# A change to a kernel

A Trainium2 kernel in raw Bass. Each change is traced through the code before it is run; then its result is given, and at the end why.

## The inputs

From the reference program:

~~~python
kernel_name = 'mk_macaron_d1_jaxref_r4_fd6251'
_drawn_inputs = setup_inputs
def setup_inputs(seed: int=0):
    np.random.seed(seed)
    _w = jnp.asarray
    def _L0_attn_setup():
        import jax, jax.numpy as jnp
        import numpy as np
        D_MODEL = 512
        N_HEADS = 16
        SEQ_LEN = 512
        BATCH = 2
        BIAS_MAX = 8.0
        def alibi_bias(n_heads, seq_len, dtype):
            pos = jnp.arange(1 - seq_len, 1, dtype=dtype)
            m = jnp.arange(1, n_heads + 1, dtype=dtype) * (BIAS_MAX / n_heads)
            slopes = 1.0 / 2.0 ** m
            return pos[None, :] * slopes[:, None]
        key = jax.random.key(seed)
        k1, k2, k3 = jax.random.split(key, 3)
        s = 1.0 / np.sqrt(D_MODEL)
        x = jax.random.normal(k1, (BATCH, SEQ_LEN, D_MODEL), dtype=jnp.float32)
        Wqkv = jax.random.normal(k2, (3 * D_MODEL, D_MODEL), dtype=jnp.float32) * s
        b_qkv = jnp.zeros((3 * D_MODEL,), dtype=jnp.float32)
        Wout = jax.random.normal(k3, (D_MODEL, D_MODEL), dtype=jnp.float32) * s
        b_out = jnp.zeros((D_MODEL,), dtype=jnp.float32)
        return {'x': x, 'Wqkv': Wqkv, 'b_qkv': b_qkv, 'Wout': Wout, 'b_out': b_out}
    _L0_attn_in = _L0_attn_setup()
    def _L0_ffn_setup():
        import jax, jax.numpy as jnp
        import numpy as np
        B, S, H, I, E, K = (4, 1024, 512, 256, 32, 4)
        key = jax.random.key(seed)
        k1, k2, k3, k4, k5, k6 = jax.random.split(key, 6)
        hidden_states = jax.random.normal(k1, (B, S, H), dtype=jnp.float32)
        topk_idx = jax.random.randint(k2, (B * S, K), 0, E)
        w = jax.random.uniform(k3, (B * S, K), dtype=jnp.float32)
        topk_weight = w / jnp.sum(w, axis=-1, keepdims=True)
        scale = 0.02
        gate_weight = jax.random.normal(k4, (E, I, H), dtype=jnp.float32) * scale
        up_weight = jax.random.normal(k5, (E, I, H), dtype=jnp.float32) * scale
        down_weight = jax.random.normal(k6, (E, H, I), dtype=jnp.float32) * scale
        return {'hidden_states': hidden_states, 'gate_weight': gate_weight, 'up_weight': up_weight, 'down_weight': down_weight, 'topk_idx': topk_idx, 'topk_weight': topk_weight}
    _L0_ffn_in = _L0_ffn_setup()
    _d = {'L0_attn_x': _L0_attn_in['x'], 'L0_attn_Wqkv': _L0_attn_in['Wqkv'], 'L0_attn_b_qkv': _L0_attn_in['b_qkv'], 'L0_attn_Wout': _L0_attn_in['Wout'], 'L0_attn_b_out': _L0_attn_in['b_out'], 'L0_ffn_gate_weight': _L0_ffn_in['gate_weight'], 'L0_ffn_up_weight': _L0_ffn_in['up_weight'], 'L0_ffn_down_weight': _L0_ffn_in['down_weight'], 'L0_ffn_topk_idx': _L0_ffn_in['topk_idx'], 'L0_ffn_topk_weight': _L0_ffn_in['topk_weight']}
    _x0 = _d['L0_attn_x']
    _d['L0_attn_x'] = jax.random.normal(jax.random.fold_in(jax.random.key(seed), 1), (8, 512, 512), dtype=_x0.dtype)
    del _x0
    return _d
def setup_inputs(seed=0):
    import zlib
    import numpy as np
    out = dict(_drawn_inputs(seed))
    spreads = {'L0_attn_b_qkv': (0.0, 0.1), 'L0_attn_b_out': (0.0, 0.1)}
    factors = {'L0_ffn_gate_weight': 3.013,
     'L0_ffn_up_weight': 2.941,
     'L0_ffn_down_weight': 2.949,
     'L0_ffn_topk_weight': 6.257}
    for name, (base, spread) in spreads.items():
        noise = np.random.default_rng([zlib.crc32(name.encode()), seed]).standard_normal(out[name].shape)
        drawn = base * np.exp(spread * noise) if base else spread * noise
        out[name] = jnp.asarray(drawn.astype(out[name].dtype))
    for name, factor in factors.items():
        out[name] = (out[name] * factor).astype(out[name].dtype)
    return out
~~~

## The kernel

This version passes the check below. Parts that the changes do not touch are left out, as marked.

~~~python
from contextlib import ExitStack
import concourse.bass as bass
from concourse import mybir
P = 128
ALU = mybir.AluOpType
ACT = mybir.ActivationFunctionType
AX = mybir.AxisListType
F32 = mybir.dt.float32
F32R = mybir.dt.float32r
BF16 = mybir.dt.bfloat16
I32 = mybir.dt.int32
T, D, E, K, I = 4096, 512, 32, 4, 256
B, S, H, HD = 8, 512, 16, 32
# ... lines 14 to 19 left out
WROW = DC * 2 * I + IC * D
# ... lines 21 to 28 left out
def ds(start, size):
    return bass.ds(start, size)
def raw(ap):
    return ap.bitcast(F32)
class Chain:
    def __init__(self, eng, sem, base=0, per=0, turn=0):
        self.eng, self.sem, self.at, self.n = eng, sem, base + turn * per, 0
    def step(self, instruction):
        instruction.then_inc(self.sem, 1)
        self.n += 1
        self.eng.wait_ge(self.sem, self.at + self.n)
def below(b, n):
    return isinstance(b, int) and b < n
def moments(v, spare, st, k):
    v.sem_inc(spare, 1)
    return v.bn_aggr(st[:, k, 6:8], st[:, k, 0:6])
def inverse_deviation(g, spare, done, turn, st, rstd):
    g.sem_inc(spare, 1)
# ... lines 47 to 49 left out
def route(nc, tb, const_d, idx_d, x_d, xn_d):
    with ExitStack() as c:
        sb = lambda name, shape, dt=F32: c.enter_context(nc.sbuf_tensor(f"r_{name}", shape, dt))
        sem = lambda name: c.enter_context(nc.semaphore(f"r_{name}"))
# ... lines 54 to 59 left out
        prev, ends, nblk, first, last, off = (small[:, n, :] for n in range(6))
# ... lines 61 to 68 left out
        xt, xo = sb("xt", [P, 4, D]), sb("xo", [P, 4, D])
# ... lines 70 to 72 left out
        s_in, s_v, s_cnt, s_pre = sem("in"), sem("v"), sem("cnt"), sem("pre")
        s_pos, s_eq, s_valp, s_valc = sem("pos"), sem("eq"), sem("valp"), sem("valc")
        s_mm, s_ln, s_spare, s_spare_g = sem("mm"), sem("ln"), sem("spare"), sem("spare_g")
        s_stat, s_mom, s_rstd = sem("stat"), sem("mom"), sem("rstd")
        s_x = [sem(f"x{k}") for k in range(4)]
        s_o = [sem(f"o{k}") for k in range(4)]
# ... lines 79 to 81 left out
        with nc.Block() as block:
            @block.sync
            def _(sp):
                sp.dma_start(cst[:, :], const_d).then_inc(s_in, 16)
                sp.dma_start(idx[:, :], idx_d).then_inc(s_in, 16)
                for k in range(4):
                    sp.dma_start(xt[:, k, :], x_d[k * P:(k + 1) * P, :]).then_inc(s_x[k], 16)
                with sp.Fori(0, NT // 4 - 1) as i:
                    for k in range(4):
                        sp.wait_ge(s_ln, i * 4 + (k + 1))
                        sp.dma_start(xn_d[ds((i * 4 + k) * P, P), :], xo[:, k, :]).then_inc(s_o[k], 16)
                        sp.dma_start(xt[:, k, :], x_d[ds((i * 4 + 4 + k) * P, P), :]).then_inc(s_x[k], 16)
# ... lines 94 to 100 left out
            def _(v):
# ... lines 102 to 119 left out
                ch.step(v.tensor_tensor_scan(last, nblk, nblk, 0.0, ALU.add, ALU.max))
                ch.step(v.tensor_tensor(first, last, nblk, ALU.subtract))
                ch.step(v.tensor_scalar(first, first, float(P), -1.0, ALU.mult, ALU.add))
                ch.step(v.tensor_tensor(first, first, prev, ALU.subtract))
                ch.step(v.tensor_tensor(off, first, ps_cnt[:, 0, :], ALU.add))
# ... lines 125 to 133 left out
                with v.Fori(0, NCH // 2) as i:
                    for h in range(2):
                        q = i * 2 + h
                        v.wait_ge(s_mm, q + 1)
                        v.tensor_tensor(eqp[:, h, :, :],
                                        posf[:, 0, ds(q * CH, CH)].unsqueeze(2).to_broadcast([P, CH, P]),
                                        row(P).unsqueeze(1).to_broadcast([P, CH, P]), ALU.is_equal)
                        v.tensor_tensor(eqc[:, h, :, :],
                                        posf[:, 1, ds(q * CH, CH)].unsqueeze(2).to_broadcast([P, CH, NB]),
                                        row(NB).unsqueeze(1).to_broadcast([P, CH, NB]),
                                        ALU.is_equal).then_inc(s_eq, 1)
                with v.Fori(0, NT // 4) as i:
                    for k in range(4):
                        v.wait_ge(s_x[k], i * 16 + 16)
                        mom = v.bn_stats(st[:, k, 0:6], xt[:, k, :])
# ... lines 149 to 154 left out
                    for k in range(4):
                        v.wait_ge(s_o[k], i * 16)
                        v.tensor_scalar(xo[:, k, :], xt[:, k, :], st[:, k, 6:7], rstd[:, 0, k:k + 1],
# ... lines 158 to 165 left out
                ch.step(v.tensor_tensor(ended[:, :, :], last[0:1, :].unsqueeze(1).to_broadcast([1, NB + 2, E]),
# ... lines 167 to 193 left out
            def _(g):
                with g.Fori(0, NCH // 2) as i:
                    for h in range(2):
                        q = i * 2 + h
                        g.wait_ge(s_eq, q + 1)
                        g.tensor_tensor(val[:, h, :, 0, :], eqc[:, h, :, :],
                                        cst[:, ds(q * CH + (C_ROW + 1), CH)].unsqueeze(2).to_broadcast([P, CH, NB]),
                                        ALU.mult).then_inc(s_valc, 1)
                with g.Fori(0, NT // 4) as i:
                    g.wait_ge(s_mom, i + 1)
                    inverse_deviation(g, s_spare_g, s_rstd, i, st, rstd)
            @block.tensor
            def _(pe):
                pe.sem_inc(s_mm, 2)
# ... lines 208 to 211 left out
                def place(q, h, first, last):
                    pe.wait_ge(s_valp, q + 1)
                    pe.wait_ge(s_valc, q + 1)
                    for j in range(CH):
                        mm = pe.matmul(ps_pair[:, :, :].rearrange("p a n -> p (a n)"), eqp[:, h, j, :],
                                       val[:, h, j, :, :].rearrange("p a n -> p (a n)"),
                                       start=(first and j == 0), stop=(last and j == CH - 1),
# ... lines 219 to 227 left out
def moe(nc, tb, name, w_d, xn_d, y_d):
    with ExitStack() as c:
        sb = lambda n, shape, dt=F32: c.enter_context(nc.sbuf_tensor(f"{name}_{n}", shape, dt))
        ps = lambda n: c.enter_context(nc.psum_tensor(f"{name}_{n}", [P, 2, 512], F32))
        sem = lambda n: c.enter_context(nc.semaphore(f"{name}_{n}"))
# ... lines 233 to 242 left out
        s_raw = [sem(f"raw{j}") for j in range(2)]
        s_gat = [sem(f"gat{j}") for j in range(2)]
        s_sca = [sem(f"sca{j}") for j in range(2)]
        s_wh, s_wl = sem("wh"), sem("wl")
        s_zero, s_it, s_ip, s_spare = sem("zero"), sem("it"), sem("ip"), sem("spare")
        s_spare_a, s_spare_v = sem("spare_a"), sem("spare_v")
        s_xt, s_xh, s_xl = sem("xt"), sem("xh"), sem("xl")
        s_gu, s_sg, s_hm = sem("gu"), sem("sg"), sem("hm")
        s_ht, s_hh, s_hl = sem("ht"), sem("hh"), sem("hl")
        s_dn, s_ob = sem("dn"), sem("ob")
# ... lines 253 to 255 left out
        def entry(eng, which, b):
            top = (E - 1, SLOT0 + 2 * WROW, SLOT0 + 2 * WROW)[which]
            return eng.value_load(blk[0:1, which, ds(b, 1)], min_val=0, max_val=top)
        with nc.Block() as block:
            @block.sync
            def _(sp):
                def load(b, j):
# ... lines 263 to 265 left out
                    with sp.If(new > 0):
                        sp.dma_start(wraw[j][:, :], w_d[ds(e * P, P), :]).then_inc(s_raw[j], 16)
                    with sp.Else():
                        sp.sem_inc(s_raw[j], 16)
# ... lines 270 to 276 left out
            def _(g):
                def gather(b, j):
                    if not below(b, 2):
                        g.wait_ge(s_xt, b - 1)
                    g.tensor_copy(it[:, j:j + 1], tb["tok"][:, ds(b, 1)]).then_inc(s_it, 1)
                    g.wait_ge(s_it, b + 1)
                    g.sem_inc(s_spare, 1)
                    g.indirect_dma_start(xg[:, j, :], None, xn_d, bass.IndirectOffsetOnAxis(it[:, j:j + 1], 0),
                                         bounds_check=tok_max, oob_is_err=False).then_inc(s_gat[j], 16)
                def scatter(b, j):
                    g.wait_ge(s_ob, b + 1)
                    g.tensor_copy(ip[:, j:j + 1], tb["pair"][:, ds(b, 1)]).then_inc(s_ip, 1)
                    g.wait_ge(s_ip, b + 1)
                    g.sem_inc(s_spare, 1)
# ... lines 291 to 309 left out
            def _(pe):
# ... lines 311 to 317 left out
                def gate_up(b, j):
                    at = pe.snap(slot[j], min_val=0, max_val=SLOT0 + 2 * WROW)
# ... lines 320 to 323 left out
                    for k in range(DC):
                        cols = ds(at + k * 2 * I, 2 * I)
# ... lines 326 to 329 left out
                def down(b, j):
                    at = pe.snap(slot[j], min_val=0, max_val=SLOT0 + 2 * WROW)
# ... lines 332 to 334 left out
                    for k in range(IC):
                        cols = ds(at + (GU + k * D), D)
# ... lines 337 to 347 left out
                slot = [pe.alloc_register(f"{name}_slot{j}") for j in range(2)]
                def find_slot(b, j):
                    pe.reg_load(slot[j], blk[0:1, 2, ds(b, 1)])
                def turn(b, j, last=False):
                    gate_up(b, j)
                    if not last:
# ... lines 354 to 356 left out
                    if not last:
# ... lines 358 to 367 left out
                turn(NB - 1, 1, last=True)
                down(NB - 1, 1)
            @block.scalar
            def _(a):
                def weights_high(b, j, new):
# ... lines 373 to 375 left out
                    a.sem_inc(s_spare_a, 1)
                    with a.If(new > 0):
                        a.activation(wh[:, ds(new, WROW)], wraw[j][:, :], ACT.Copy).then_inc(s_wh, 1)
# ... lines 379 to 426 left out
            def _(v):
                def weights_low(b, j, new):
                    v.wait_ge(s_wh, b + 1)
                    v.sem_inc(s_spare_v, 1)
                    with v.If(new > 0):
                        v.tensor_tensor(wl[:, ds(new, WROW)], wraw[j][:, :], wh[:, ds(new, WROW)].bitcast(F32),
# ... lines 433 to 455 left out
                    if ahead:
                        weights_low(b + 2, j, new)
                weights_low(0, 0, entry(v, 1, 0))
                weights_low(1, 1, entry(v, 1, 1))
                rows_low(0, 0)
                turn(0, 0)
                turn(1, 1)
                with v.Fori(1, NB // 2 - 1) as i:
                    for j in range(2):
                        turn(i * 2 + j, j)
                turn(NB - 2, 0, ahead=False)
                turn(NB - 1, 1, ahead=False)
def attend(nc, tb, d):
    NG, HG, TB = H // 4, 4, S // P
# ... lines 470 to 475 stand in the diff
        for g in range(NG):
            if not (last and g >= 2):
                found += [("q", g), ("k", g)]
            if g == 1 and not last:
                found += [("x", t) for t in range(TB)]
            if g == 3 and not last:
                found += [("v", t) for t in range(TB)]
            if not (last and g == 3):
                found += [("m", g)]
            if g == 3:
                found += [("o", t) for t in range(TB)]
        return found
    FIRST = [("x", t) for t in range(TB)] + [("q", 0), ("k", 0), ("q", 1), ("k", 1), ("m", 0)]
# ... lines 489 to 492 left out
    class Bank:
        def __init__(self, b):
            self.b = b
            self.first = b is None
            self.order = FIRST if self.first else uses(isinstance(b, int))
            self.base = 0 if self.first else b * NU + N0
        def number(self, name, i):
            return self.base + self.order.index((name, i))
        def bank(self, name, i):
            return (self.order.index((name, i)) + (0 if self.first else N0)) % 2
        def reads(self, n):
            acts = sum(x == "v" for x, _ in self.order[:max(n, 0)])
            vecs = max(n, 0) - acts
            if self.first:
# ... lines 507 to 510 left out
        def freed(self, name, i):
            return self.reads(self.order.index((name, i)) - 1)
        def read(self, name, i):
            return self.reads(self.order.index((name, i)) + 1)
    with ExitStack() as c:
        sb = lambda n, shape, dt=F32: c.enter_context(nc.sbuf_tensor(f"a_{n}", shape, dt))
        ps = lambda n, shape: c.enter_context(nc.psum_tensor(f"a_{n}", shape, F32))
        sem = lambda n: c.enter_context(nc.semaphore(f"a_{n}"))
# ... lines 519 to 525 left out
        stq, stk = sb("stq", [KROWS, 2 * HG, S], F32R), sb("stk", [KROWS, 2 * HG, S], F32R)
        qk3 = sb("qk3", [P, 2, 3, S], F32R)
        biases = sb("biases", [34, 2, S], F32R)
        bias_r, brow = biases[0:H, :, :], biases[32:34, :, :]
        y4 = sb("y4", [P, RY, D])
        xt = sb("xt", [P, TB, D])
        xn = sb("xn", [P, 2, D])
        free = sb("free", [P, 1])
        xth, xtl = sb("xth", [P, DC, S], F32R), sb("xtl", [P, DC, S], F32R)
# ... lines 535 to 539 left out
        pt = [sb("pt0", [P, HG, S]), sb("pt1", [P, HG, S - P])]
        ct = sb("ct", [P, S])
        cth, ctl = sb("cth", [P, DC, S], F32R), sb("ctl", [P, DC, S], F32R)
        x2 = sb("x2", [P, TB, D])
        st, rstd = sb("st", [P, 2, 4, 8]), sb("rstd", [P, 2, 2, 4])
        s_spare_v, s_spare_g, s_spare_s = sem("spare_v"), sem("spare_g"), sem("spare_s")
        with ExitStack() as c1:
            bias, ones_r = xt[0:H, 0, :], qk3[0:H, 0, 0, :]
            rows, rows_l, ones = xt[32:33, 1:3, :], xth[32:33, 0:2, :], xt[32:34, 0, 0:P]
# ... lines 549 to 553 left out
            with nc.Block() as block:
                @block.sync
                def _(sp):
# ... lines 557 to 562 left out
                    for row in (0, 1):
                        for st_, at in ((stq, 3 * HD), (stk, 3 * HD + 2)):
                            sp.dma_start(raw(st_[at + row:at + row + 1, :, :]),
# ... lines 566 to 599 left out
                    g.tensor_copy(bias_r[:, 0, :], bias).then_inc(s_c, 1)
                    g.wait_ge(s_c, 3)
                    g.tensor_tensor(bias_r[:, 1, :], bias, bias_r[:, 0, :].bitcast(F32), ALU.subtract)
                    g.tensor_copy(masks[:, :, :], cst[:, C_ID:C_ID + 3 * P].rearrange("p (m n) -> p m n", m=3))
                    g.tensor_scalar(wk[:, :], wk[:, :], 0.5, None, ALU.mult)
                    g.memset(rstd[:, :, 1, :], -0.5)
        psa, psb, psw = ps("psa", [P, 2, S]), ps("psb", [P, 2, S]), ps("psw", [P, 2, S])
        psc, pss = ps("psc", [P, S]), ps("pss", [P, S])
        s_y = [sem(f"y{r}") for r in range(RY)]
        s_xin, s_acc, s_x1o = sem("xin"), sem("acc"), sem("x1o")
        s_st, s_mom, s_rd, s_xn = sem("st"), sem("mom"), sem("rd"), sem("xn")
        s_w, s_wfa, s_wfd = sem("w"), sem("wfa"), sem("wfd")
        s_xh, s_qc, s_qh, s_stk = sem("xh"), sem("qc"), sem("qh"), sem("stk")
        s_a, s_am, s_mh, s_mr = sem("a"), sem("am"), sem("mh"), sem("mr")
# ... lines 614 to 620 stand in the diff
            def _(sp):
                def load_x(b):
                    if not (whole(b) and b == 0):
# ... lines 624 to 631 stand in the diff
                def load_rows(b, some):
                    for m in some:
                        k, t, r = m // TB, m % TB, m % RY
                        if not (whole(b) and b == 0 and m < RY):
                            sp.wait_ge(s_acc, b * NY + (m - RY + 1))
                        sp.sem_inc(s_spare_s, 1)
                        sp.dma_start(y4[:, r, :], d["y"][ds((b * S + t * P) * K, P * K), :].rearrange(
                            "(p k) n -> p k n", k=K)[:, k, :]).then_inc(s_y[r], 16)
                def store_x1(b):
                    sp.wait_ge(s_acc, b * NY + NY)
                    sp.sem_inc(s_spare_s, 1)
                    sp.dma_start(d["x1"][ds(b * S, S), :].rearrange("(t p) n -> p t n", p=P), xt[:, :, :]
                                 ).then_inc(s_x1o, 16)
                def stacks(u, g4):
                    slot = (g4 % 2) * HG
                    sp.wait_ge(s_qh, u + 1)
                    if not below(u, 2):
                        sp.wait_ge(s_b, u * 16 - 16)
                    for j in range(HG):
                        rows = slice(j * HD, (j + 1) * HD)
                        for n, to in enumerate((stq, stk)):
                            sp.dma_start(raw(to[0:3 * HD, slot + j, :]), raw(qk3[rows, n, :, :])).then_inc(s_stk, 16)
# ... lines 654 to 672 stand in the diff
                    sp.dma_start(x2[:, :, :], d["x1"][ds(b * S, S), :].rearrange("(t p) n -> p t n", p=P)
                                 ).then_inc(s_xr, 16)
                def batch(b):
                    last = whole(b)
                    for g in range(NG):
                        if g == 0 and not last:
                            load_rows(b + 1, range(RY))
                            load_x(b + 1)
                            load_rows(b + 1, range(RY, NY // 2))
                        if g == 1 and not last:
                            load_rows(b + 1, range(NY // 2 + RY, NY))
                        if not (last and g >= 2):
                            stacks(b * NG + (g + 2), (g + 2) % NG)
                        if g == 0 and not last:
                            load_rows(b + 1, range(NY // 2, NY // 2 + RY))
                        if g == 1 and not last:
# ... lines 689 to 695 stand in the diff
                stacks(0, 0)
                stacks(1, 1)
# ... lines 698 to 705 stand in the diff
                    g.wait_ge(mom, b + 1)
                    inverse_deviation(g, s_spare_g, rd, b, st[:, which, :, :], rstd[:, which, :, :])
# ... lines 708 to 730 stand in the diff
                    acts, vecs = bk.freed(name, i)
                    for s, n in ((s_wfa, acts), (s_wfd, vecs)):
                        if not (bk.first and n == 0):
                            pe.wait_ge(s, n)
                    return psw[:, bk.bank(name, i), :]
                def product(out, lhs, rhs, chunks, begun=False):
                    for k in chunks:
                        for n, (p, q) in enumerate(((0, 0), (0, 1), (1, 0))):
                            mm = pe.matmul(out, lhs[p](k), rhs[q](k), start=(k == 0 and n == 0 and not begun),
                                           stop=(k == DC - 1 and n == 2))
                    return mm
                def biased(out, which, lhs, rhs):
                    pe.matmul(out, ones2, brow[:, which, :], start=True, stop=False)
                    return product(out, lhs, rhs, range(DC), begun=True)
                def turn_x(bk, nb, t):
                    out = take(bk, "x", t)
                    pe.wait_ge(s_xn, nb * TB + (t + 1))
                    for k in range(DC):
                        mm = pe.transpose(out[:, k * P:(k + 1) * P], xn[:, t % 2, k * P:(k + 1) * P], ident)
                    mm.then_inc(s_w, 1)
                def project(out, g4, n, chunks):
# ... lines 752 to 760 stand in the diff
                        out = psa[:, t % 2, 0:(t + 1) * P]
                        pe.matmul(out, stq[0:3 * HD + 2, h, t * P:(t + 1) * P], stk[0:3 * HD + 2, h, 0:(t + 1) * P],
                                  start=True, stop=False)
                        pe.matmul(psa[:, t % 2, t * P:(t + 1) * P], masks[:, 0, :], masks[:, 1, :],
                                  start=False, stop=True).then_inc(s_a, 1)
                def turn_maxima(bk, u, i, slot):
                    out = take(bk, "m", i)
                    pe.wait_ge(s_am, u * 16 + 16)
                    pe.transpose(out[0:HG * TB, 0:P], mx[:, slot, :], ident).then_inc(s_w, 1)
                def values(bk, tiles):
                    for t in tiles:
                        out = take(bk, "v", t)
                        biased(out, 0, [lambda k, x=x: x[:, k, t * P:(t + 1) * P] for x in (xth, xtl)],
                               [lambda k, w=w: w[:, k, 2 * D:3 * D] for w in wqkv]).then_inc(s_w, 1)
                def output(bk, b):
                    pe.wait_ge(s_ch, b * NG + NG)
                    for t in range(TB):
                        out = take(bk, "o", t)
                        biased(out, 1, [lambda k, x=x: x[:, k, t * P:(t + 1) * P] for x in (cth, ctl)],
                               [lambda k, w=w: w[:, k, :] for w in wout]).then_inc(s_w, 1)
                def context(u, g, kt, part):
                    if part == 0:
                        pe.wait_ge(s_e, u * 16 + (kt * HG + HG + 1))
                        if kt == 0 and not below(u, 1):
                            pe.wait_ge(s_ct, u)
                    for j in range(HG):
                        at = (g * HG + j) * HD
                        mm = pe.matmul((psc, pss)[part][j * HD:(j + 1) * HD, kt * P:S],
                                       cst[:, C_ONE:C_ONE + HD] if part else vt[:, kt, at:at + HD],
                                       pt[kt % 2][:, j, 0:S - kt * P], start=(kt == 0), stop=(kt == TB - 1),
# ... lines 791 to 797 stand in the diff
                        pe.wait_ge(s_wfa, b * TB + TB)
                    for kt in range(TB):
                        for j in range(HG):
                            n, h = kt * HG + j, (g % 2) * HG + j
                            pe.wait_ge(s_e, u * 16 + n)
                            out = psb[:, n % 2, 0:S - kt * P]
                            pe.matmul(out, stk[:, h, kt * P:(kt + 1) * P], stq[:, h, kt * P:S],
                                      start=True, stop=False)
                            pe.matmul(psb[:, n % 2, 0:P], masks[:, 0, :], masks[:, 2, :],
                                      start=False, stop=True).then_inc(s_b, 1)
                            if kt == 0 and qk_on:
                                if j == 0:
                                    k_out = take(bk, "k", g)
                                mm = project(k_out, (g + 2) % NG, 1, (j,))
                                if j == HG - 1:
# ... lines 813 to 818 stand in the diff
                    last, bk = whole(b), Bank(b)
                    for g in range(NG):
                        u = b * NG + g
                        qk_on, a_on = not (last and g >= 2), not (last and g == 3)
                        if qk_on:
                            out = take(bk, "q", g)
# ... lines 825 to 837 stand in the diff
                                    values(bk, (2 + j,))
                            if g == 1 and not last:
                                turn_x(bk, b + 1, TB - 1)
                            turn_maxima(bk, u + 1, g, (g + 1) % 2)
                    output(bk, b)
                bk = Bank(None)
                pe.sem_inc(s_pv, 1)
                for t in range(TB):
                    turn_x(bk, 0, t)
                pe.wait_ge(s_wfd, TB)
                for g in range(2):
                    for n, name in enumerate("qk"):
# ... lines 850 to 856 stand in the diff
                    batch(b)
                batch(B - 1)
            @block.scalar
            def _(a):
                def high(bk, u, i, g4, n):
                    name = "qk"[n]
                    a.wait_ge(s_w, bk.number(name, i) + 1)
                    if not below(u, 1):
                        a.wait_ge(s_stk, u * STK)
                    a.activation(qk3[:, n, 0:2 + n:1 + n, :],
                                 psw[:, bk.bank(name, i), :].unsqueeze(1).to_broadcast([P, 2, S]), ACT.Identity,
                                 bias=bqk[:, n * DC + g4:n * DC + g4 + 1]).then_inc(s_qc, 1)
                def rows_high(bk, b):
                    for t in range(TB):
# ... lines 871 to 878 left out
                def probabilities(u, kt):
                    for j in range(HG):
# ... lines 881 to 884 left out
                        a.activation(pt[kt % 2][:, j, 0:S - kt * P], psb[:, n % 2, 0:S - kt * P],
                                     ACT.Exp).then_inc(s_e, 1)
                def maxima(u, slot):
                    a.wait_ge(s_mh, u * 2 + 2)
                    for r, m in enumerate((mh, ml)):
                        at = 3 * HD + 2 + r
                        a.dma_start(raw(stq[at:at + 1, slot * HG:(slot + 1) * HG, :].rearrange(
                            "a h (t q) -> a (h t) q", q=P)), raw(m[:, :])).then_inc(s_mr, 16)
                def batch(b):
                    last, bk = whole(b), Bank(b)
                    for g in range(NG):
                        u = b * NG + g
                        for kt in range(TB):
                            if kt in (0, 2) and not (last and g >= 2):
                                high(bk, u + 2, g, (g + 2) % NG, kt // 2)
                            probabilities(u, kt)
                        if g == 1 and not last:
                            rows_high(bk, b + 1)
                        if g == 3 and not last:
                            values(bk)
                        if not (last and g == 3):
                            maxima(u + 1, (g + 1) % 2)
                bk = Bank(None)
                a.sem_inc(s_e, 1)
# ... lines 909 to 914 left out
                with a.Fori(0, B - 1) as b:
                    batch(b)
                batch(B - 1)
            @block.vector
            def _(v):
                def sums(b, some):
                    for m in some:
# ... lines 922 to 927 left out
                        v.scalar_tensor_tensor(xt[:, t, :], y4[:, r, :], wk[:, ds(b * NY + (t * K + k), 1)],
                                               xt[:, t, :], ALU.mult, ALU.add).then_inc(s_acc, 1)
                def means(b):
                    v.wait_ge(s_acc, b * NY + NY)
                    for t in range(TB):
                        ins = v.bn_stats(st[:, 0, t, 0:6], xt[:, t, :])
                    ins.then_inc(s_st, 1)
                    v.wait_ge(s_st, b + 1)
                    for t in range(TB):
                        ins = moments(v, s_spare_v, st[:, 0, :, :], t)
                    ins.then_inc(s_mom, 1)
                def normed(out, src, which, t):
                    return v.tensor_scalar(out, src, st[:, which, t, 6:7], rstd[:, which, 0, t:t + 1],
                                           ALU.subtract, ALU.mult)
                def row(bk, b, t):
                    if t == 0:
# ... lines 944 to 949 stand in the diff
                    at = slice(t * P, (t + 1) * P)
                    v.tensor_tensor(xtl[:, :, at], psw[:, bk.bank("x", t), :].rearrange("p (k n) -> p k n", k=DC),
                                    xth[:, :, at].bitcast(F32), ALU.subtract).then_inc(s_wfd, 1)
                def low(bk, u, i, g4, n):
                    v.wait_ge(s_qc, u * 2 + (n + 1))
                    v.scalar_tensor_tensor(qk3[:, n, 2 - n, :], psw[:, bk.bank("qk"[n], i), :],
                                           bqk[:, n * DC + g4:n * DC + g4 + 1], qk3[:, n, 0, :].bitcast(F32),
                                           ALU.add, ALU.subtract).then_inc(s_wfd, 1)
                    if n:
                        v.memset(free[:, :], 0.0).then_inc(s_qh, 1)
                def maxima(u, slot, j):
                    for t in range(TB):
                        n = j * TB + t
                        v.wait_ge(s_a, u * 16 + (n + 1))
                        v.tensor_reduce(mx[:, slot, n:n + 1], psa[:, t % 2, 0:(t + 1) * P], AX.X,
# ... lines 965 to 976 left out
                def normalise(u):
                    v.wait_ge(s_pv, u * 4 + 5)
                    if not below(u, 1):
                        v.wait_ge(s_ch, u)
                    v.reciprocal(ct[:, :], pss[:, :]).then_inc(s_rs, 1)
                    v.wait_ge(s_rs, u + 1)
                    v.tensor_tensor(ct[:, :], psc[:, :], ct[:, :], ALU.mult).then_inc(s_ct, 1)
                def output(bk, b):
                    v.wait_ge(s_xr, b * 16 + 16)
                    for t in range(TB + 1):
                        if t < TB:
                            v.wait_ge(s_w, bk.number("o", t) + 1)
                            v.tensor_tensor(x2[:, t, :], psw[:, bk.bank("o", t), :], x2[:, t, :],
                                            ALU.add).then_inc(s_wfd, 1)
                        if t:
                            v.wait_ge(s_wfd, bk.read("o", t - 1)[1])
                            ins = v.bn_stats(st[:, 1, t - 1, 0:6], x2[:, t - 1, :])
                    ins.then_inc(s_x2, 1)
                    v.wait_ge(s_x2, b + 1)
# ... lines 996 to 1009 stand in the diff
                        u = b * NG + g
                        for n in range(2):
                            if not (last and g >= 2):
                                low(bk, u + 2, g, (g + 2) % NG, n)
                            if g < 2 and not last:
                                at = (2 * g + n) * RY
# ... lines 1016 to 1025 stand in the diff
                                        row_low(bk, b + 1, j - 2)
                                    row(bk, b + 1, j)
                            if g == 1 and not last:
                                for t in (2, 3):
                                    row_low(bk, b + 1, t)
                            negated(bk, u + 1, g)
                        if g < 3:
                            normalise(u)
                    output(bk, b)
                bk = Bank(None)
                sums(0, range(NY))
                means(0)
                for t in range(TB + 2):
                    if t >= 2:
# ... lines 1040 to 1048 left out
                with v.Fori(0, B - 1) as b:
                    batch(b)
                batch(B - 1)
def final(nc, tb, d, out_d):
    with ExitStack() as c:
        sb = lambda n, shape, dt=F32: c.enter_context(nc.sbuf_tensor(f"z_{n}", shape, dt))
        sem = lambda n: c.enter_context(nc.semaphore(f"z_{n}"))
        R = 4
        y4, xt = sb("y4", [P, R, K, D]), sb("xt", [P, R, D])
        wk = sb("wk", [P, NT * K])
        s_w, s_w2 = sem("w"), sem("w2")
        s_in = [sem(f"in{r}") for r in range(R)]
        s_out = [sem(f"out{r}") for r in range(R)]
        s_done = [sem(f"done{r}") for r in range(R)]
        s_acc_v, s_acc_g, s_scaled, s_spare_s = sem("acc_v"), sem("acc_g"), sem("scaled"), sem("spare_s")
        with nc.Block() as block:
            @block.sync
            def _(sp):
                sp.dma_start(wk[:, :], d["wk"]).then_inc(s_w, 16)
                def load(i, r):
                    t = i * R + r
                    sp.dma_start(y4[:, r, :, :], d["y"][ds(t * (P * K), P * K), :].rearrange(
                        "(p k) n -> p k n", k=K)).then_inc(s_in[r], 16)
                    sp.dma_start(xt[:, r, :], d["x2"][ds(t * P, P), :]).then_inc(s_in[r], 16)
                def store(i, r):
                    sp.wait_ge(s_done[r], i + 1)
                    sp.sem_inc(s_spare_s, 1)
                    sp.dma_start(out_d[ds((i * R + r) * P, P), :], xt[:, r, :]).then_inc(s_out[r], 16)
                for r in range(R):
                    load(0, r)
                with sp.Fori(0, NT // R - 1) as i:
                    for r in range(R):
                        store(i, r)
                        sp.wait_ge(s_out[r], i * 16 + 16)
                        sp.sem_inc(s_spare_s, 1)
# ... lines 1084 to 1089 left out
            def _(v):
# ... lines 1091 to 1093 left out
                with v.Fori(0, NT // R) as i:
                    for m, r in enumerate(range(0, R, 2)):
                        t, at = i * R + r, i * (R // 2 * (K - 1)) + m * (K - 1)
                        v.wait_ge(s_in[r], i * 32 + 32)
                        for k in range(K):
                            if k:
                                v.wait_ge(s_acc_v, at + k)
                            v.scalar_tensor_tensor(xt[:, r, :], y4[:, r, k, :], wk[:, ds(t * K + k, 1)],
                                                   xt[:, r, :], ALU.mult, ALU.add).then_inc(
                                                       s_acc_v if k < K - 1 else s_done[r], 1)
            @block.scalar
            def _(a):
                a.wait_ge(s_w2, 1)
                with a.Fori(0, NT // R) as i:
                    for r in range(1, R, 2):
                        t = i * R + r
                        a.wait_ge(s_in[r], i * 32 + 32)
                        for k in range(K):
                            ins = a.activation(y4[:, r, k, :], y4[:, r, k, :], ACT.Copy,
                                               scale=wk[:, ds(t * K + k, 1)])
                        ins.then_inc(s_scaled, 1)
            @block.gpsimd
            def _(g):
                with g.Fori(0, NT // R) as i:
                    for m, r in enumerate(range(1, R, 2)):
                        at = i * (R // 2 * (K - 1)) + m * (K - 1)
                        g.wait_ge(s_scaled, i * (R // 2) + (m + 1))
                        for k in range(K):
                            if k:
                                g.wait_ge(s_acc_g, at + k)
                            g.tensor_tensor(xt[:, r, :], xt[:, r, :], y4[:, r, k, :], ALU.add).then_inc(
                                s_acc_g if k < K - 1 else s_done[r], 1)
def macaron(nc, x, idx, wk, w, wqkv, bqk, bvo, wout, const, bias, out):
    with ExitStack() as c:
        sb = lambda n, shape, dt=F32: c.enter_context(nc.sbuf_tensor(n, shape, dt))
# ... lines 1129 to 1132 left out
        hbm = lambda n, shape: nc.dram_tensor(n, shape, F32, kind="Internal").ap()
        xn = hbm("xn_rows", (T, D))
        y = hbm("y_rows", (NP, D))
        d = {"x": x, "y": y, "wk": wk, "wqkv": wqkv, "bqk": bqk, "bvo": bvo, "wout": wout,
             "bias": bias, "x1": hbm("x1_rows", (T, D)), "x2": hbm("x2_rows", (T, D)), "xn": xn}
        route(nc, tb, const, idx, x, xn)
        moe(nc, tb, "f1", w, xn, y)
        attend(nc, tb, d)
        moe(nc, tb, "f2", w, xn, y)
# ... lines 1142 to 1153 left out
def alibi():
# ... lines 1155 to 1157 left out
    return (np.arange(1 - S, 1, dtype=np.float32)[None, :] * slopes[:, None]).astype(np.float32)
def kernel(L0_attn_x, L0_attn_Wqkv, L0_attn_b_qkv, L0_attn_Wout, L0_attn_b_out, L0_ffn_gate_weight,
# ... lines 1160 to 1188 left out
    return r.results[0]["out"].reshape(B, S, D)
~~~

## The check

Each version is built for the chip and then run in the instruction-level simulator with its race detector on. The run must end, and the outputs must be finite and agree with the reference within bounds. A version can fail by a data race, a semaphore race, a deadlock, NaN or inf, wrong values, a read of memory that it has not written, or a refusal by the build. The simulator fills memory that was never written with NaN and refuses most reads of bytes that still belong to an earlier tile.

## Change 1, to the kernel above

~~~diff
--- before.py
+++ after.py
@@ -470,6 +470,7 @@
     CQ = 3 * D
     STK = 16 * (2 * HG + 2)
     SCALE = float(HD) ** -0.5
+    A_AT = range(8, 16)
     RY, NY = 4, TB * K
     def uses(last):
         found = []
@@ -614,7 +615,8 @@
         s_b, s_e, s_pv = sem("b"), sem("e"), sem("pv")
         s_rs, s_ct, s_cc, s_ch = sem("rs"), sem("ct"), sem("cc"), sem("ch")
         s_xr, s_x2, s_x2o = sem("xr"), sem("x2"), sem("x2o")
-        s_mom2, s_rd2, s_n2, s_n2o = sem("mom2"), sem("rd2"), sem("n2"), sem("n2o")
+        s_mom2, s_rd2, s_n2 = sem("mom2"), sem("rd2"), sem("n2")
+        s_n2o = [sem(f"n2o{r}") for r in range(2)]
         whole = lambda b: isinstance(b, int)
         with nc.Block() as block:
             @block.sync
@@ -624,8 +626,6 @@
                         sp.wait_ge(s_xn, b * TB)
                         sp.sem_inc(s_spare_s, 1)
                         sp.wait_ge(s_x1o, b * 16)
-                        sp.sem_inc(s_spare_s, 1)
-                        sp.wait_ge(s_n2o, b * 16 - 16)
                     sp.sem_inc(s_spare_s, 1)
                     sp.dma_start(xt[:, :, :], d["x"][ds(b * S, S), :].rearrange("(t p) n -> p t n", p=P)
                                  ).then_inc(s_xin, 16)
@@ -654,19 +654,11 @@
                     for r in range(2):
                         sp.dma_start(raw(stk[3 * HD + r:3 * HD + r + 1, slot:slot + HG, :]),
                                      raw(bias_r[g4 * HG:(g4 + 1) * HG, r, :])).then_inc(s_stk, 16)
-                def outputs(b):
-                    at = ds(b * S, S)
-                    sp.wait_ge(s_x2, b + 1)
-                    sp.sem_inc(s_spare_s, 1)
-                    sp.dma_start(d["x2"][at, :].rearrange("(t p) n -> p t n", p=P), x2[:, :, :]).then_inc(s_x2o, 16)
-                    sp.wait_ge(s_n2, b + 1)
-                    sp.sem_inc(s_spare_s, 1)
-                    sp.dma_start(d["xn"][at, :].rearrange("(t p) n -> p t n", p=P), xt[:, :, :]).then_inc(s_n2o, 16)
                 def residual(b):
                     if not (whole(b) and b == 0):
                         sp.wait_ge(s_x2o, b * 16)
                         sp.sem_inc(s_spare_s, 1)
-                        sp.wait_ge(s_n2, b)
+                        sp.wait_ge(s_n2, b * TB)
                         sp.sem_inc(s_spare_s, 1)
                     sp.wait_ge(s_x1o, b * 16 + 16)
                     sp.sem_inc(s_spare_s, 1)
@@ -689,7 +681,6 @@
                             store_x1(b + 1)
                         if g == 1:
                             residual(b)
-                    outputs(b)
                 load_x(0)
                 load_rows(0, range(NY))
                 store_x1(0)
@@ -698,8 +689,6 @@
                 with sp.Fori(0, B - 1) as b:
                     batch(b)
                 batch(B - 1)
-                sp.wait_ge(s_x2o, 16 * B)
-                sp.wait_ge(s_n2o, 16 * B)
             @block.gpsimd
             def _(g):
                 def inverse(b, which, mom, rd):
@@ -708,23 +697,37 @@
                 def split_context(b, g4):
                     u = b * NG + g4
                     g.wait_ge(s_ct, u + 1)
+                    g.sem_inc(s_spare_g, 1)
                     g.wait_ge(s_w, b * NU + N0)
                     g.sem_inc(s_spare_g, 1)
                     g.tensor_copy(cth[:, g4, :], ct[:, :]).then_inc(s_cc, 1)
                     g.wait_ge(s_cc, u + 1)
                     g.tensor_tensor(ctl[:, g4, :], ct[:, :], cth[:, g4, :].bitcast(F32),
                                     ALU.subtract).then_inc(s_ch, 1)
+                def outputs(b):
+                    at = ds(b * S, S)
+                    g.wait_ge(s_x2, b + 1)
+                    g.sem_inc(s_spare_g, 1)
+                    g.dma_start(d["x2"][at, :].rearrange("(t p) n -> p t n", p=P), x2[:, :, :]).then_inc(s_x2o, 16)
+                    inverse(b, 1, s_mom2, s_rd2)
+                    for t in range(TB):
+                        g.wait_ge(s_n2, b * TB + (t + 1))
+                        g.sem_inc(s_spare_g, 1)
+                        g.dma_start(d["xn"][ds(b * S + t * P, P), :], xn[:, t % 2, :]).then_inc(s_n2o[t % 2], 16)
                 def batch(b):
                     last = whole(b)
                     for g4 in range(NG):
                         if g4 == 1 and not last:
                             inverse(b + 1, 0, s_mom, s_rd)
                         split_context(b, g4)
-                    inverse(b, 1, s_mom2, s_rd2)
+                    outputs(b)
                 inverse(0, 0, s_mom, s_rd)
                 with g.Fori(0, B - 1) as b:
                     batch(b)
                 batch(B - 1)
+                g.wait_ge(s_x2o, 16 * B)
+                for r in range(2):
+                    g.wait_ge(s_n2o[r], 32 * B)
             @block.tensor
             def _(pe):
                 def take(bk, name, i):
@@ -752,9 +755,9 @@
                     cols = slice(n * D + g4 * P, n * D + (g4 + 1) * P)
                     return product(out, [lambda k, w=w: w[:, k, cols] for w in wqkv],
                                    [lambda k, x=x: x[:, k, :] for x in (xth, xtl)], chunks)
-                def scores_row(u, slot, j):
+                def scores_row(u, slot, j, *tiles):
                     h = slot * HG + j
-                    for t in range(TB):
+                    for t in tiles:
                         n = j * TB + t
                         if not (below(u, 1) and n < 2):
                             pe.wait_ge(s_am, u * 16 + (n - 1))
@@ -791,7 +794,7 @@
                                        skip_group_check=True)
                     if part == 1:
                         mm.then_inc(s_pv, 1)
-                def attention(bk, b, g, qk_on):
+                def attention(bk, b, g, qk_on, a_on):
                     u = b * NG + g
                     pe.wait_ge(s_mr, u * 32 + 32)
                     if g == 0:
@@ -813,6 +816,11 @@
                                     mm.then_inc(s_w, 1)
                             if kt and j % 2:
                                 context(u, g, kt - 1, j // 2)
+                            if a_on and n in A_AT:
+                                if n == A_AT[0]:
+                                    pe.wait_ge(s_stk, u * STK + 2 * STK)
+                                i = A_AT.index(n)
+                                scores_row(u + 1, (g + 1) % 2, i // TB, i % TB)
                     for part in (0, 1):
                         context(u, g, TB - 1, part)
                 def batch(b):
@@ -825,13 +833,13 @@
                             if g == 2:
                                 pe.wait_ge(s_wfd, bk.read("x", TB - 1)[1])
                             project(out, (g + 2) % NG, 0, range(DC)).then_inc(s_w, 1)
-                        attention(bk, b, g, qk_on)
+                        attention(bk, b, g, qk_on, a_on)
                         if a_on:
-                            pe.wait_ge(s_stk, u * STK + 2 * STK)
                             if g == 3:
                                 values(bk, (0, 1))
                             for j in range(HG):
-                                scores_row(u + 1, (g + 1) % 2, j)
+                                scores_row(u + 1, (g + 1) % 2, j,
+                                           *[t for t in range(TB) if j * TB + t >= len(A_AT)])
                                 if g == 1 and j and not last:
                                     turn_x(bk, b + 1, j - 1)
                                 if g == 3 and j < 2:
@@ -850,7 +858,7 @@
                         project(take(bk, name, g), g, n, range(DC)).then_inc(s_w, 1)
                 pe.wait_ge(s_stk, STK)
                 for j in range(HG):
-                    scores_row(0, 0, j)
+                    scores_row(0, 0, j, *range(TB))
                 turn_maxima(bk, 0, 0, 0)
                 values(bk, range(TB))
                 with pe.Fori(0, B - 1) as b:
@@ -944,6 +952,8 @@
                         v.wait_ge(s_rd, b * 2 + 2)
                     if t >= 2:
                         v.wait_ge(s_w, bk.number("x", t - 2) + 1)
+                    elif not bk.first:
+                        v.wait_ge(s_n2o[t], b * 32 - 32)
                     normed(xn[:, t % 2, :], xt[:, t, :], 0, t).then_inc(s_xn, 1)
                 def row_low(bk, b, t):
                     v.wait_ge(s_xh, b * TB + (t + 1))
@@ -996,14 +1006,13 @@
                     for t in range(TB):
                         ins = moments(v, s_spare_v, st[:, 1, :, :], t)
                     ins.then_inc(s_mom2, 1)
-                    if whole(b):
-                        v.wait_ge(s_n2o, (B - 1) * 16)
-                    else:
-                        v.wait_ge(s_x1o, b * 16 + 32)
                     v.wait_ge(s_rd2, b * 2 + 2)
                     for t in range(TB):
-                        ins = normed(xt[:, t, :], x2[:, t, :], 1, t)
-                    ins.then_inc(s_n2, 1)
+                        if t >= 2:
+                            v.wait_ge(s_n2o[t % 2], b * 32 + 16)
+                        elif whole(b):
+                            v.wait_ge(s_n2o[t], b * 32)
+                        normed(xn[:, t % 2, :], x2[:, t, :], 1, t).then_inc(s_n2, 1)
                 def batch(b):
                     last, bk = whole(b), Bank(b)
                     for g in range(NG):
@@ -1016,10 +1025,12 @@
                                 sums(b + 1, range(at, at + RY))
                         if g == 1 and not last:
                             means(b + 1)
-                        if g == 3:
+                        if last and g == 3:
                             normalise(u)
-                        if not (last and g == 3):
+                        else:
                             for j in range(HG):
+                                if g == 3 and j == len(A_AT) // TB:
+                                    normalise(u)
                                 maxima(u + 1, (g + 1) % 2, j)
                                 if g == 1 and not last:
                                     if j >= 2:
~~~

### Trace

1. Hunks in order.
 - New `A_AT = range(8, 16)`.
 - `s_n2o` becomes a pair of semaphores indexed by `xn` slot.
 - `load_x` loses its `s_n2o` wait.
 - `outputs` leaves sync; `residual` waits `s_n2, b * TB`; the final sync waits go.
 - gpsimd gains `outputs`, with DMAs from `x2` and `xn`, a spare increment in `split_context`, and the final waits.
 - `scores_row` takes tiles. `attention` issues eight of them into `psa` at n = 8..15, after a moved `s_stk` wait.
 - vector `row` waits `s_n2o[t]`; `output` writes `xn[:, t % 2, :]` instead of `xt`, with `s_n2` per tile; `normalise` at g = 3 moves inside the maxima loop.

2. `load_x` without `s_n2o`. Who still uses `xt`? Its readers are `normed(... xt[:, t, :], 0, t)`, counted by `s_xn`, and the x1 store. Its other writer, the second norm, now goes to `xn`. For batch nb, `s_xn >= 4*nb` and `s_x1o >= 16*nb` cover all earlier batches. The removed vector wait `s_x1o, b * 16 + 32` protected `xt` from that same departed write. Nothing is left uncovered.

3. `xn` inside `output(b)`, b = 0. Tile 0 writes slot 0 and `s_n2` becomes 1; gpsimd waits 0*4+1 and issues a DMA adding 16 to `s_n2o[0]`. Tile 1 does the same in slot 1. Tile 2 waits `s_n2o[0] >= 16`, so the first DMA has landed; the second DMA on that semaphore is issued only after `s_n2 >= 3`, which follows that wait. Two DMAs on one semaphore are therefore never in flight together, which the Trainium skill's DMA page warns about. After the batch each semaphore holds 32. At b = 3 the tile 2 wait is 112 = 96 + 16. Final: `32 * B` = 256 = 8 batches x 2 x 16. The counts agree.

4. Does tile 0 or 1 of `output(b)` overwrite rows still wanted by a transpose or a DMA? In a looped batch, `row(bk, b + 1, t)` at g = 1 used the same slots. Before it, `s_n2o[t] >= (b+1)*32 - 32` = 32*b drains all earlier stores. PE's reads of rows 2 and 3 end before `row_low` for t = 2, 3, which waits `s_xh`; that count comes from the scalar copy of the transposed tile, behind `s_w`. Vector passes both before leaving g = 1. In the last batch no `row` runs, and `elif whole(b): v.wait_ge(s_n2o[t], b * 32)` waits 224 = 7*32. Ordered on both paths.

5. Does `row` overwrite `xn` early? First call: `bk.first`, no prior DMA. b = 0 loop trip: parameter 1 gives a wait of 0, and indeed no store exists. b = 1: 32, both stores of batch 0. For t >= 2 the wait on `s_w` of `x, t-2` remains. Closed for every trip.

6. `x2`. gpsimd stores it after `s_x2 >= b+1`, raised after the last `bn_stats`, which itself waited `bk.read("o", t - 1)[1]`. Vector's `normed` only reads `x2` beside the store. `residual(b)` overwrites it after `s_x2o >= 16*b` and `s_n2 >= 4*b`, meaning all four norms of batch b-1. The factor TB matches the new increment per tile.

7. gpsimd against vector in `output`: vector raises `s_x2`, then `s_mom2`, then waits `s_rd2`. gpsimd waits `s_x2`, issues the store, runs `inverse`, then waits `s_n2`. Vector's tile 2 wait needs only a DMA whose `s_n2` is already raised. No cycle. The next `inverse(b + 1, 0, ...)` lies at g4 = 1, ahead of vector's `row`, as before.

8. The early scores: are the operands ready at n = 8? The wait is `(u+2)*STK`, the completion of stacks(u+1), which sync issues one g earlier, after `s_b >= 16*u`, so after attention u-1. Could stacks(u+2) fill that count? They need `s_qh`, which descends from `high(u+2)`, and that waits `s_stk >= (u+2)*STK` itself. They also wait for `s_b` of all of attention u. The scores read rows 0:98 of the other slot, while scalar's maxima DMAs write rows 98 and 99. Safe.

9. `psa` banks. At n = 8, tile 0 of u+1 waits `s_am >= (u+1)*16 - 1`; n = 9 waits (u+1)*16; both were met by the maxima of u before `turn_maxima`. At n = 10 the wait is (u+1)*16 + 1, vector's first reduction of bank 0. At n = 15, i = 7, the wait is (u+1)*16 + 6. Each waits for the previous reader of its own bank. The open groups in `psc` and `pss` are other tensors, and the projection into `psw` finishes at n = 3.

10. Can vector reach those maxima while PE stands at n = 10? It first runs `low` for q (projected before attention) and for k (finished at n = 3; scalar's `high` at kt = 2 precedes `probabilities(u, 2)` and needs only tiles up to 7). At g = 0, sums 0..7 need rows that sync loads before stacks(u+2). At g = 1, rows 8..11 are loaded after attention of g = 0, and rows 12..15 before the g = 1 stacks. `means` follows. `row(0)` after j = 0 needs `s_rd`, which depends on `s_ct` of g = 0. None needs PE past n = 9 of the present attention.

11. g = 1, j = 2: `row(2)` needs `turn_x(0)`, which PE issues at j = 1 after attention. PE leaves attention needing six maxima, from vector's j = 0 and 1; `row(0)` between them and `row(1)` after them wait on nothing from PE's remaining work. `row_low(0)` follows scalar's `rows_high`, after the last probabilities. Progress holds.

12. g = 3: would `normalise(u)` block? It waits `s_pv, u * 4 + 5`, raised at attention's end. Eight scores are in attention and `len(A_AT) // TB` = 2, so vector serves j = 0 and 1 first, then normalises. At its old place this would have stopped PE at n = 10. In the last batch `a_on` is false and the branch `if last and g == 3` normalises at once. Remaining tiles: `j * TB + t >= 8` gives j = 2, 3, so 16 scores in all.

13. Legality: the gpsimd DMAs move fp32 between SBUF and DRAM without cast, transpose or PSUM. The x2 store keeps its old access pattern. One more semaphore is small growth. gpsimd now drains both stores before the block ends. The bodies at 965 to 976 and 881 to 884 are not printed, but the diff does not alter them.

14. No fault was found. The riskiest new access is vector's write of `xn` in `output` while earlier stores or transposes may be reading it; the waits on `s_n2o` and `row_low`'s wait on `s_xh` close it. The riskiest schedule, PE waiting on vector at n = 10, is closed by the position of `normalise`. The forecast is a pass, with some doubt left for the unprinted lines.

Verdict before the run: it passes the check (chance of passing: 88 in 100).

### Result

The version passed the check.

## Why change 1 passed

A near version failed with a data race:

~~~text
RaceCondition: Single-core race (core 0)
WRITE(a_xn) without proper synchronization with prior op READ(a_xn) that updates a_n2o0 to 224, but this WRITE only waited on a_n2o0 >= 208. The prior op is SDMA packets on SWDGE queue 0 (qPoolDynamic) engines 0,1,2,3,4,5,6,7,8,9,10,11,12,13,14,15 (#353 on engine 0).
Prior Instruction I-2413 :  PL DMACopy out=[dt.float32@xn_rows_set:R[Pool_tmp_2411][[512, 128], [1, 512]], R64[Pool_bcreg1_lo:Pool_bcreg1_hi]] in=[dt.float32@a_xn_set:[[1024, 128], [1, 512]], R64[Pool_bcreg1_lo:Pool_bcreg1_hi]] queue=qPoolDynamic mode=Copy oob_is_err=True cce_op=AluOpType.bypass single_packet=False ant_dge_precooked=False  update:S[a_n2o0]+=16
[cut]
~~~

From that version to this one:

~~~diff
--- before.py
+++ after.py
@@ -1011,4 +1011,6 @@
                         if t >= 2:
                             v.wait_ge(s_n2o[t % 2], b * 32 + 16)
+                        elif whole(b):
+                            v.wait_ge(s_n2o[t], b * 32)
                         normed(xn[:, t % 2, :], x2[:, t, :], 1, t).then_inc(s_n2, 1)
                 def batch(b):
~~~

The easiest place to break is the last batch. `output` now writes `xn[:, t % 2, :]`, the buffer that gpsimd's stores to `d["xn"]` are still reading. In a looped batch, `row` at g = 1 waits `s_n2o[t]` for `b * 32 - 32`, called with b + 1, which drains every store of that slot from earlier batches before `output` writes it. In the last batch `row` is not called, so only `elif whole(b): v.wait_ge(s_n2o[t], b * 32)` remains: 7 * 32 = 224.

The near version lacks exactly those two lines. Its message has a write of `a_xn` that waited on `a_n2o0 >= 208` against the store I-2413 that raises it to 224. 208 is 6 * 32 + 16, the tile 2 wait of batch 6; 224 is that tile's own store. The unordered write is therefore likely tile 0 of batch 7; the excerpt does not name the writing instruction. Tile 1 has the same gap on the other semaphore (not run).

The deciding rule is the message's, and the Trainium skill's DMA page agrees: of the counts on the completion semaphore, only the full one shows that a DMA is done. The kernel before the change waited `s_n2o, (B - 1) * 16` in the last batch.

On a chip. No chip run of this version is shown, and a pass in the simulator leaves that open.

The trace in hindsight. The forecast was right. Step 4 decided it: it separated the looped path from the last batch and recounted 224. Step 3's 112 and 256, step 5's 0 and 32, step 8's (u+2)*STK and rows 0:98, step 9's offsets -1, 0, +1 and +6, and step 12's 16 scores all recount correctly.

Step 2 is false in "Its readers are" and "Its other writer": `bn_stats` in `means` also reads `xt`, and the accumulation in `sums` both reads and writes it; both precede that batch's `normed`, so its conclusion stands.

Step 4's `s_xh` link rests on the left-out body of `rows_high`; step 9's release of `psa` rests on the left-out `s_am` increment. The pass settles the deadlock doubts of steps 10 to 12 in the simulator only.

To carry over. When a store's source moves to a buffer shared with another phase, list every writer of each slot on the looped path and in the peeled last batch, and check that each waits for the slot's last store count, since a wait inherited from a skipped phase is absent there.
